# A change to a kernel

A Trainium2 kernel in raw Bass. Each change is traced through the code before it is run; then its result is given, and at the end why.

## The inputs

From the reference program:

~~~python
kernel_name = 'mk_decoder_preln_d2_seqx_r8_97f2d3'
~~~

The reference program's inputs, by name, type and shape:

~~~text
x: float32 [64, 128, 128]
ctx_1024: float32 [64, 77, 128]
mask_Bx1x1xS2_bk0: bool [64, 1, 1, 77]
L0_attn_Wq: float32 [8, 128, 16]
L0_attn_bq: float32 [8, 16]
L0_attn_Wk: float32 [8, 128, 16]
L0_attn_bk: float32 [8, 16]
L0_attn_Wv: float32 [8, 128, 16]
L0_attn_bv: float32 [8, 16]
L0_attn_Wc2q: float32 [8, 16, 8]
L0_attn_bc2q: float32 [8, 8]
L0_attn_Wo: float32 [128, 128]
L0_attn_bo: float32 [128]
L0_attn_g1: float32 [128]
L0_attn_beta1: float32 [128]
L0_attn_g2: float32 [128]
L0_attn_beta2: float32 [128]
L0_attn_W1: float32 [128, 512]
L0_attn_b1: float32 [512]
L0_attn_Wm: float32 [512, 8]
L0_attn_bm: float32 [8]
L0_attn_Wqo: float32 [8, 512]
L0_attn_bqo: float32 [512]
L0_attn_W2: float32 [512, 128]
L0_attn_b2: float32 [128]
L0_xattn_Wq: float32 [128, 128]
L0_xattn_bq: float32 [128]
L0_xattn_Wk: float32 [128, 128]
L0_xattn_bk: float32 [128]
L0_xattn_Wv: float32 [128, 128]
L0_xattn_bv: float32 [128]
L0_xattn_Wo: float32 [128, 128]
L0_xattn_bo: float32 [128]
L0_ffn_router_w: float32 [8, 128]
L0_ffn_gate_w: float32 [8, 352, 128]
L0_ffn_up_w: float32 [8, 352, 128]
L0_ffn_down_w: float32 [8, 128, 352]
L1_attn_wq_w: float32 [128, 128]
L1_attn_wq_b: float32 [128]
L1_attn_wk_w: float32 [128, 128]
L1_attn_wk_b: float32 [128]
L1_attn_wv_w: float32 [128, 128]
L1_attn_wv_b: float32 [128]
L1_attn_wo_w: float32 [128, 128]
L1_attn_wo_b: float32 [128]
L1_xattn_Wq: float32 [128, 128]
L1_xattn_bq: float32 [128]
L1_xattn_Wk: float32 [128, 128]
L1_xattn_bk: float32 [128]
L1_xattn_Wv: float32 [128, 128]
L1_xattn_bv: float32 [128]
L1_xattn_Wc: float32 [128, 128]
L1_xattn_bc: float32 [128]
L1_ffn_w1: float32 [512, 128]
L1_ffn_b1: float32 [512]
L1_ffn_w2: float32 [128, 512]
L1_ffn_b2: float32 [128]
~~~

## The kernel

This version passes the check below. Parts that the changes do not touch are left out, as marked.

~~~python
import math
from contextlib import ExitStack
import numpy as np
import concourse.bass as bass
from concourse import mybir
F32 = mybir.dt.float32
BF16 = mybir.dt.bfloat16
ALU = mybir.AluOpType
ACT = mybir.ActivationFunctionType
AX = mybir.AxisListType
P = 128
D = 128
S = 128
GB = 4
T = GB * S
LN_EPS = 1e-5
H16, HD8 = 16, 8
TERMS = 6
ROWS = HD8 * TERMS
HALF = 64
MASKED = -(2.0 ** 100)
def wait(eng, sem, value):
    if isinstance(value, int) and value <= 0:
        return
    eng.wait_ge(sem, value)
def wait_apart(eng, sem, value, waits_met):
# ... lines 27 to 37 stand in the diff
                iteration(3 * r + (first + j), (first + j) % 3)
    else:
        for g in range(first, first + 3 * rounds):
            iteration(g, g % 3)
    for g in range(first + 3 * rounds, n_groups + after):
# ... lines 43 to 48 stand in the diff
    NK = GB * TK
    chunks = [(0, 6), (6, 12), (12, 16)] if cross else [(0, 4), (4, 8), (8, 12), (12, 16)]
    NCH = len(chunks)
    PAIRS = H16 // 2
    ctx = ExitStack()
    with ctx:
        def sb(n, shape, dt=F32):
            return ctx.enter_context(nc.sbuf_tensor(f"{name}_{n}", shape, dt))
        def ps(n, shape):
            return ctx.enter_context(nc.psum_tensor(f"{name}_{n}", shape, F32))
        def sem(n):
            return nc.alloc_semaphore(f"{name}_{n}")
        wq, wk, wv, wo = (sb(n, [D, D]) for n in ("wq", "wk", "wv", "wo"))
        bq, bk = sb("bq", [D, 1]), sb("bk", [D, 1])
        bqs = sb("bqs", [D, 1])
# ... lines 64 to 69 stand in the diff
        rstd = sb("rstd", [P, GB])
        xn = sb("xn", [P, GB, D])
        xnT = sb("xnT", [D, T])
        qf, kf = sb("qf", [D, T]), sb("kf", [D, NK])
        r1q, r1k = sb("r1q", [D, T]), sb("r1k", [D, NK])
        q3, k3 = sb("q3", [D, 3, T], BF16), sb("k3", [D, 3, NK], BF16)
        V9 = sb("V9", [P, 3, GB, H16, HD8 + 1])
        negm = sb("negm", [P, 2, H16, GB])
        mT = sb("mT", [GB * H16, 2, S], BF16)
        PR = sb("PR", [P, GB, H16, S])
        rs = sb("rs", [P, 2, H16])
# ... lines 81 to 87 stand in the diff
        if mask == "given":
            mask_u8 = sb("mask_u8", [1, n_groups * NK], mybir.dt.uint8)
            mask_bf = sb("mask_bf", [1, n_groups * NK], BF16)
# ... lines 91 to 101 stand in the diff
        pool_set = sem("pool_set")
        setup = sem("setup")
        ones_in = sem("ones_in")
        ctx_in = sem("ctx_in")
        bn_done, stats, var_ready, rstd_ready, xn_ready = (sem(n) for n in ("bn_done", "stats", "var_ready", "rstd_ready", "xn_ready"))
        xnT_ps, xnT_sb, cT_ps, cT_sb = (sem(n) for n in ("xnT_ps", "xnT_sb", "cT_ps", "cT_sb"))
        q_ps, q_sb, k_ps, k_sb, v_ps, v_sb = (sem(n) for n in ("q_ps", "q_sb", "k_ps", "k_sb", "v_ps", "v_sb"))
        q_split, k_split, q_written, k_written, q_stacked, k_stacked = (sem(n) for n in ("q_split", "k_split", "q_written", "k_written", "q_stacked", "k_stacked"))
        mask_row = sem("mask_row")
        s1_ps, s1_max = sem("s1_ps"), sem("s1_max")
        m_ps, m_sb, m_written, m_stacked = (sem(n) for n in ("m_ps", "m_sb", "m_written", "m_stacked"))
        s2_ps, p_sb = sem("s2_ps"), sem("p_sb")
        o_ps, o_rs, o_sb, oT_ps, oT_sb, y_ps, x_biased, x_out = (sem(n) for n in ("o_ps", "o_rs", "o_sb", "oT_ps", "oT_sb", "y_ps", "x_biased", "x_out"))
        N_WEIGHTS = 8
        N_SETUP = 5 if mask == "given" else 4
        Q_READS = 4
        K_READS = 4 if mask else 2
        with nc.Block() as block:
            @block.sync
            def _(sp):
                for dst, src in ((wq, w["wq"]), (wk, w["wk"]), (wv, w["wv"]), (wo, w["wo"]), (bq, w["bq"]), (bk, w["bk"])):
                    sp.dma_start(dst[:, :], src).then_inc(weights_in, 16)
                for dst, src in ((bv, w["bv"]), (bo, w["bo"])):
                    sp.dma_start(dst[:, :], src.broadcast_to([P, D])).then_inc(weights_in, 16)
# ... lines 126 to 174 stand in the diff
                nc.gpsimd.memset(eps[:, :], LN_EPS).then_inc(pool_set, 1)
                nc.gpsimd.memset(zero2[:, :], 0.0).then_inc(setup, 1)
                wait(pool, pool_set, 2)
                if mask == "given":
                    wait(pool, ones_in, 16)
                    nc.gpsimd.tensor_scalar(mask_bf[:, :], mask_u8[:, :], MASKED, 0.0, ALU.mult, ALU.add).then_inc(setup, 1)
                wait(pool, weights_in, 16 * N_WEIGHTS)
                def split(first, full, rest, parts, done, g):
                    wait(pool, first, 2 * g + 2)
                    nc.gpsimd.tensor_tensor(rest[:, :], full[:, :], parts[:, 0, :], ALU.subtract).then_inc(done, 1)
                    nc.gpsimd.tensor_tensor(parts[:, 1, :], full[:, :], parts[:, 0, :], ALU.subtract).then_inc(done, 1)
# ... lines 186 to 193 stand in the diff
                        wait(pool, stats, a + 1)
                        nc.gpsimd.tensor_tensor(vare[:, :], mv[:, :, 1], eps[:, :], ALU.add).then_inc(var_ready, 1)
                        wait(pool, var_ready, a + 1)
                        nc.gpsimd.tensor_tensor(rstd[:, :], vare[:, :], minus_half[:, :], ALU.pow).then_inc(rstd_ready, 1)
                    if does(g, 0, n_groups):
# ... lines 199 to 208 stand in the diff
                scale = 1.0 / math.sqrt(HD8)
                nc.scalar.activation(bqs[:, :], bq[:, :], ACT.Copy, scale=scale).then_inc(setup, 1)
                wait(act, setup, N_SETUP)
                def exps(g, b):
                    for h in range(2):
                        n = 8 * g + 2 * b + h
                        wait(act, s2_ps, n + 1)
                        if h == 0 and b % 2 == 0:
# ... lines 217 to 242 stand in the diff
                        nc.scalar.activation(k3[:, 0, :], mB[:, 0:NK], ACT.Identity, bias=bk[:, 0:1], scale=1.0).then_inc(k_sb, 1)
                        nc.scalar.activation(kf[:, :], mB[:, 0:NK], ACT.Identity, bias=bk[:, 0:1], scale=1.0).then_inc(k_sb, 1)
# ... lines 245 to 254 stand in the diff
                nc.vector.memset(V9[:, :, :, :, HD8:HD8 + 1], 1.0).then_inc(setup, 1)
                wait(dve, weights_in, 16 * N_WEIGHTS)
                def maxima(g, b):
                    for c, (h0, h1) in enumerate(chunks):
                        n = NCH * (GB * g + b) + c
                        wait(dve, s1_ps, n + 1)
                        if b == 0 and c == 0:
                            wait(dve, m_ps, g)
                        nc.vector.tensor_reduce(negm[:, 0, h0:h1, b],
                                                s1[(NCH * b + c) % 2][:, 0:(h1 - h0) * TK].rearrange("p (h t) -> p h t", t=TK),
                                                axis=AX.X, op=ALU.max, negate=True).then_inc(s1_max, 1)
                def heads_out(g, j):
# ... lines 267 to 273 stand in the diff
                    nc.vector.tensor_tensor(On[:, 2 * j:2 * j + 2, :, :].rearrange("p b h e -> p (b h) e"),
                                            bank[:, :, :, 0:HD8].rearrange("p b h e -> p (b h) e"),
# ... lines 276 to 297 stand in the diff
                        for b in range(GB):
# ... lines 299 to 308 stand in the diff
                        wait(dve, m_ps, g + 2)
                        wait(dve, m_written, 32 * (g + 1))
                        nc.vector.tensor_copy(mT[:, 0, :], mA[0:GB * H16, 0:S]).then_inc(m_sb, 1)
                        wait(dve, m_sb, 2 * (g + 1) + 1)
# ... lines 313 to 331 stand in the diff
                wait(pe, weights_in, 16 * N_WEIGHTS)
                wait(pe, setup, N_SETUP)
                def scores_rows(g, k, b):
                    if b == 0:
                        wait(pe, q_stacked, 16 * Q_READS * (g + 1))
                        wait(pe, k_stacked, 16 * K_READS * (g + 1))
                    for c, (h0, h1) in enumerate(chunks):
                        n = NCH * (GB * g + b) + c
                        wait(pe, s1_max, n - 1)
                        for h in range(h0, h1):
                            last = nc.tensor.matmul(s1[(NCH * b + c) % 2][:, (h - h0) * TK:(h - h0 + 1) * TK],
                                                    QST[:, k, h, b * S:(b + 1) * S], KST[:, k, h // 2, b * TK:(b + 1) * TK],
                                                    start=True, stop=True)
                        last.then_inc(s1_ps, 1)
                def scores_keys(g, k, b):
                    if b == 0:
                        wait(pe, m_stacked, 32 * (g + 1))
                    for h in range(2):
                        n = 8 * g + 2 * b + h
                        wait(pe, p_sb, n - 1)
                        for j in range(4):
                            pair = 4 * h + j
                            last = nc.tensor.matmul(s2[h][0:TK, 2 * j:2 * j + 2, :], KST[:, k, pair, b * TK:(b + 1) * TK],
                                                    QST[:, k, 2 * pair:2 * pair + 2, b * S:(b + 1) * S], start=True, stop=True)
                        last.then_inc(s2_ps, 1)
                def values(g, k, j):
                    bank = (mA if j == 0 else mB)[:, 0:2 * H16 * (HD8 + 1)].rearrange("p (b h e) -> p b h e", b=2, h=H16)
                    wait(pe, v_sb, g + 1)
                    for b in range(2):
                        bb = 2 * j + b
                        wait(pe, p_sb, 8 * g + 2 * bb + 2)
                        for h in range(H16):
# ... lines 364 to 377 stand in the diff
                        if isinstance(g, int) and g < 1:
                            wait(pe, q_sb, 2 * a)
                            wait(pe, m_sb, 2 * (g + 1))
# ... lines 381 to 444 stand in the diff
QMAX = 127.0
CLIP = 1e-5
def ternary_ffn(nc, env, n_groups, w):
    x, ident = env["x"], env["ident"]
    ctx = ExitStack()
    with ctx:
        def sb(n, shape, dt=F32):
            return ctx.enter_context(nc.sbuf_tensor(f"ffn_{n}", shape, dt))
        def ps(n, shape, dt=F32):
            return ctx.enter_context(nc.psum_tensor(f"ffn_{n}", shape, dt))
# ... lines 455 to 465 left out
        stat6 = sb("stat6", [P, GB, 6])
# ... lines 467 to 472 left out
        vare2, spare = sb("vare2", [P, GB]), sb("spare", [P, 1])
        out1, out2 = sb("out1", [P, 3, GB]), sb("out2", [P, 3, GB])
        big1, int1 = sb("big1", [P, GB, D]), sb("int1", [P, GB, D], BF16)
        int1T = sb("int1T", [D, 3, T], BF16)
# ... lines 477 to 482 left out
        xT_bank = ps("xT", [P, T], BF16)
# ... lines 484 to 488 left out
        bn_done, stats, var_ready, rstd_ready, xn_done, q1_ready, r1_ready, chain1, int1_ready, xT_ps, xT_sb = (
            sem(n) for n in ("bn_done", "stats", "var_ready", "rstd_ready", "xn_done", "q1_ready", "r1_ready", "chain1", "int1_ready", "xT_ps", "xT_sb"))
# ... lines 491 to 493 left out
        t_ps, t_sb, y_ps, x_biased, x_out = (sem(n) for n in ("t_ps", "t_sb", "y_ps", "x_biased", "x_out"))
        with nc.Block() as block:
            @block.sync
            def _(sp):
                sp.dma_start(w1f[:, :], w["w1"]).then_inc(weights_in, 16)
                sp.dma_start(w2f[:, :, :], w["w2"].rearrange("(c p) n -> p c n", p=P)).then_inc(weights_in, 16)
                sp.dma_start(b1[:, :], w["b1"].broadcast_to([P, FF])).then_inc(weights_in, 16)
                sp.dma_start(b2[:, :], w["b2"].broadcast_to([P, D])).then_inc(weights_in, 16)
                wait(sp, weights_in, 64)
            @block.gpsimd
            def _(pool):
# ... lines 505 to 508 left out
                def iteration(g, k):
# ... lines 510 to 524 left out
                    if does(g, 0, n_groups):
                        wait(pool, xn_done, g + 1)
                        xg = x[:, bass.ds(GB * g, GB), :]
# ... lines 528 to 538 left out
            def _(act):
                wait(act, weights_in, 64)
                def iteration(g, k):
                    a, b = g + 2, g + 1
                    A, B, C = does(g, 2, n_groups), does(g, 1, n_groups), does(g, 0, n_groups)
# ... lines 544 to 567 left out
            def _(dve):
# ... lines 569 to 597 left out
                def iteration(g, k):
                    a, b, ka, kb = g + 2, g + 1, (k + 2) % 3, (k + 1) % 3
                    A, B, C = does(g, 2, n_groups), does(g, 1, n_groups), does(g, 0, n_groups)
# ... lines 601 to 623 left out
                    if A:
                        wait(dve, rstd_ready, a + 1)
                        for j in range(GB):
                            last = nc.vector.tensor_scalar(xn[:, j, :], x[:, bass.ds(GB * a + j, 1), :].rearrange("p o c -> p (o c)"),
# ... lines 628 to 632 left out
                        factors(r1_ready, m1, r1, a1, i1, f1, out1, ka, 0, chain1, a)
                        for j in range(GB):
                            last = nc.vector.tensor_scalar(big1[:, j, :], xn[:, j, :], f1[:, j:j + 1], MAGIC, ALU.mult, ALU.add)
# ... lines 636 to 639 left out
                    if B:
                        wait(dve, max2, b + 1)
                        factors(r2_ready, m2, r2, a2, i2, f2, out2, kb, 1, chain2, b)
                        for j in range(GB):
                            last = nc.vector.tensor_scalar(big2[:, j, :], hid[:, j, :], f2[:, j:j + 1], MAGIC, ALU.mult, ALU.add)
# ... lines 645 to 647 left out
                        nc.vector.tensor_scalar(int2[:, kb, :, :], big2[:, :, :], MAGIC, QMAX, ALU.subtract, ALU.min).then_inc(int2_ready, 1)
                    if C:
                        wait(dve, x_biased, g + 1)
                        wait(dve, y_ps, GB * g + GB)
                        for j in range(GB):
                            xj = x[:, bass.ds(GB * g + j, 1), :].rearrange("p o c -> p (o c)")
                            last = nc.vector.scalar_tensor_tensor(xj, y_bank[:, j, :], out2[:, k, j:j + 1], xj, ALU.mult, ALU.add)
                        last.then_inc(x_out, 1)
                groups_loop(dve, n_groups, iteration)
                wait(dve, x_out, n_groups)
            @block.tensor
            def _(pe):
# ... lines 660 to 664 left out
                def iteration(g, k):
                    a, b, ka, kb = g + 2, g + 1, (k + 2) % 3, (k + 1) % 3
                    A, B, C = does(g, 2, n_groups), does(g, 1, n_groups), does(g, 0, n_groups)
                    for j in range(GB):
                        if B:
# ... lines 670 to 672 left out
                            nc.tensor.matmul(h_bank[j % 2][:, :], int1T[:, kb, j * S:(j + 1) * S], w1i[:, :], start=True, stop=True).then_inc(h_ps, 1)
                        if C:
# ... lines 675 to 681 left out
                            if j == 0:
                                wait(pe, x_out, g)
                            for c in range(FCH):
                                last = nc.tensor.matmul(y_bank[:, j, :], int2T[:, j % 2, c * P:(c + 1) * P], w2i[:, c, :], start=(c == 0), stop=(c == FCH - 1))
                            last.then_inc(y_ps, 1)
                    if A:
                        wait(pe, int1_ready, a + 1)
                        wait(pe, xT_sb, a)
                        for j in range(GB):
# ... lines 691 to 700 stand in the diff
    ctx = ExitStack()
    with ctx:
        def sb(n, shape, dt=F32):
            return ctx.enter_context(nc.sbuf_tensor(f"comp_{n}", shape, dt))
# ... lines 705 to 716 left out
        with nc.Block() as block:
            @block.sync
            def _(sp):
# ... lines 720 to 722 left out
                for dst, src in ((b1, q["b1"]), (bqo, q["bqo"])):
                    for c in range(CH):
                        sp.dma_start(dst[:, c:c + 1], src[c * P:(c + 1) * P].unsqueeze(1)).then_inc(loaded, 16)
                sp.dma_start(bm[:, :], q["bm"].unsqueeze(0).broadcast_to([P, NQ])).then_inc(loaded, 16)
                sp.dma_start(b2[:, :], q["b2"].unsqueeze(0).broadcast_to([P, D])).then_inc(loaded, 16)
# ... lines 728 to 735 left out
            def _(dve):
                nc.vector.memset(env["w_out"][:, :, :], 0.0).then_inc(zeroed, 1)
                wait(dve, loaded, 16 * 17)
                nc.vector.tensor_copy(b1w[:, :, :], b1[:, :].unsqueeze(2).broadcast_to([P, CH, P])).then_inc(spread, 1)
                nc.vector.tensor_copy(bqow[:, :, :], bqo[:, :].unsqueeze(2).broadcast_to([P, CH, P])).then_inc(spread, 1)
                wait(dve, product, 4)
                nc.vector.tensor_copy(env["w_in"][:, :], banks[0][:, 0:NQ]).then_inc(read, 1)
                nc.vector.tensor_tensor(env["b_in"][:, :], banks[1][:, 0:NQ], bm[:, :], ALU.add).then_inc(read, 1)
                nc.vector.tensor_tensor(env["b_out"][:, :], banks[3][:, 0:D], b2[:, :], ALU.add).then_inc(read, 1)
# ... lines 745 to 755 left out
def quantum_block(nc, env, n_groups, q):
    x, ident = env["x"], env["ident"]
    H, HD, NQ = 8, 16, 8
# ... lines 759 to 763 left out
    with ctx:
        def sb(n, shape, dt=F32):
            return ctx.enter_context(nc.sbuf_tensor(f"a0_{n}", shape, dt))
        def ps(n, shape):
            return ctx.enter_context(nc.psum_tensor(f"a0_{n}", shape, F32))
# ... lines 769 to 771 left out
        env.update(w_in=sb("w_in", [D, NQ]), b_in=sb("b_in", [P, NQ]), w_out=sb("w_out", [P, GB, D]), b_out=sb("b_out", [P, D]))
        quantum_composites(nc, env, q)
        wq, wk, wv, wo, wc, blocks = (sb(n, [D, D]) for n in ("wq", "wk", "wv", "wo", "wc", "blocks"))
        bq, bk, bc = sb("bq", [D, 1]), sb("bk", [D, 1]), sb("bc", [D, 1])
        bv, bo, g1, beta1, g2, beta2 = (sb(n, [P, D]) for n in ("bv", "bo", "g1", "beta1", "g2", "beta2"))
# ... lines 777 to 781 left out
        xnT = sb("xnT", [D, T])
# ... lines 783 to 791 left out
        oT, resid, r, x1, x1b, x1T, y, yh = (sb(n, [P, GB, D]) for n in ("oT", "resid", "r", "x1", "x1b", "x1T", "y", "yh"))
# ... lines 793 to 796 left out
        pt_b, o_b, mA, mB = ps("pt_b", [P, 4, S]), ps("o_b", [P, GB, H, HD]), ps("mA", [P, 512]), ps("mB", [P, 512])
# ... lines 798 to 809 left out
        N = n_groups
        def loop(eng, iteration):
            groups_loop(eng, N, iteration, after=2)
        with nc.Block() as block:
            @block.sync
            def _(sp):
# ... lines 816 to 828 left out
                def iteration(g, k):
                    a, b, ka, kb = g + 2, g + 1, (k + 2) % 3, (k + 1) % 3
# ... lines 831 to 856 left out
                nc.vector.tensor_copy(spare[:, :], norm["stat6"][:, 0, 0:1])
# ... lines 858 to 864 left out
            spare = sb("spare", [P, 1])
            @block.gpsimd
            def _(pool):
# ... lines 868 to 880 left out
                def iteration(g, k):
                    a, d, e, ka = g + 2, g - 1, g - 2, (k + 2) % 3
# ... lines 883 to 900 left out
                    if does(g, -2, N):
# ... lines 902 to 906 left out
                        xg = x[:, bass.ds(GB * e, GB), :]
# ... lines 908 to 918 left out
            def _(act):
# ... lines 920 to 927 left out
                def iteration(g, k):
                    a, b, d, e, ka = g + 2, g + 1, g - 1, g - 2, (k + 2) % 3
                    A, B, C, DD, E = (does(g, s, N) for s in (2, 1, 0, -1, -2))
# ... lines 931 to 1000 left out
            def _(dve):
# ... lines 1002 to 1025 left out
                def iteration(g, k):
                    a, b, d, e, ka = g + 2, g + 1, g - 1, g - 2, (k + 2) % 3
                    A, B, C, DD, E = (does(g, s, N) for s in (2, 1, 0, -1, -2))
# ... lines 1029 to 1034 left out
                        nc.vector.tensor_copy(spare[:, :], norms[0]["stat6"][:, 0, 0:1])
# ... lines 1036 to 1121 left out
            def _(pe):
# ... lines 1123 to 1152 left out
                def iteration(g, k):
                    a, b, d, e, ka, kb = g + 2, g + 1, g - 1, g - 2, (k + 2) % 3, (k + 1) % 3
                    A, B, C, DD, E = (does(g, s, N) for s in (2, 1, 0, -1, -2))
# ... lines 1156 to 1242 left out
EXPERTS, INNER = 8, 352
def experts(nc, env, n_groups, w):
    x, ident = env["x"], env["ident"]
# ... lines 1246 to 1249 left out
    N = n_groups
    ctx = ExitStack()
    with ctx:
        def sb(n, shape, dt=F32):
            return ctx.enter_context(nc.sbuf_tensor(f"moe_{n}", shape, dt))
        def ps(n, shape, dt=F32):
            return ctx.enter_context(nc.psum_tensor(f"moe_{n}", shape, dt))
# ... lines 1257 to 1264 left out
        stat6, mv, vare, rstd, spare = sb("stat6", [P, GB, 6]), sb("mv", [P, GB, 2]), sb("vare", [P, GB]), sb("rstd", [P, GB]), sb("spare", [P, 1])
        xn = sb("xn", [P, GB, D])
        xnT = sb("xnT", [D, 3, T])
        top, score, first = sb("top", [P, GB]), sb("score", [P, GB, EXPERTS]), sb("first", [P, GB])
# ... lines 1269 to 1276 left out
        weights_in, consts, bn_done, stats, var_ready, rstd_ready, xn_ready = (
            sem(n) for n in ("weights_in", "consts", "bn_done", "stats", "var_ready", "rstd_ready", "xn_ready"))
        xnT_ps, xnT_sb, logits_ps, top_sb, score_sb, first_sb, chosen_sb, chosen_ps, chosenT_sb = (
            sem(n) for n in ("xnT_ps", "xnT_sb", "logits_ps", "top_sb", "score_sb", "first_sb", "chosen_sb", "chosen_ps", "chosenT_sb"))
        pick_ps, mine_sb, g_ps, u_ps, gated_sb, hid_sb, d_ps, yT_sb, y_ps, x_out = (
            sem(n) for n in ("pick_ps", "mine_sb", "g_ps", "u_ps", "gated_sb", "hid_sb", "d_ps", "yT_sb", "y_ps", "x_out"))
        N_WEIGHTS = 3 + CH
        with nc.Block() as block:
# ... lines 1285 to 1308 left out
            def _(act):
                wait(act, weights_in, 16 * N_WEIGHTS)
                def iteration(g, k):
                    a, ka = g + 1, (k + 1) % 3
                    A, B = does(g, 1, N), does(g, 0, N)
# ... lines 1314 to 1334 left out
            def _(dve):
# ... lines 1336 to 1342 left out
                def iteration(g, k):
                    a, ka = g + 1, (k + 1) % 3
                    A, B = does(g, 1, N), does(g, 0, N)
# ... lines 1346 to 1395 left out
            def _(pe):
# ... lines 1397 to 1408 left out
                def iteration(g, k):
                    a, ka = g + 1, (k + 1) % 3
                    A, B = does(g, 1, N), does(g, 0, N)
# ... lines 1412 to 1454 left out
    x, ident = env["x"], env["ident"]
# ... lines 1456 to 1474 left out
    QST, KST = env["QST"], env["KST"]
# ... lines 1476 to 1513 left out
def plain_phase(nc, env, n_groups, name, a, names, cross, mask):
    wq, bq, wk, bk, wv, bv, wo, bo = names
# ... lines 1516 to 1521 left out
    with ctx:
        env = dict(env)
        env["QST"] = ctx.enter_context(nc.sbuf_tensor(f"{name}_QST", [P, 3, H16, T], BF16))
        env["KST"] = ctx.enter_context(nc.sbuf_tensor(f"{name}_KST", [P, 3, H16 // 2, T], BF16))
# ... lines 1526 to 1532 left out
            "ident": ctx.enter_context(nc.sbuf_tensor("ident", [P, P], F32)),
        }
        n_groups = n_seqs // GB
# ... lines 1536 to 1584 left out
~~~

## The check

Each version is built for the chip and then run in the instruction-level simulator with its race detector on. The run must end, and the outputs must be finite and agree with the reference within bounds. A version can fail by a data race, a semaphore race, a deadlock, NaN or inf, wrong values, a read of memory that it has not written, or a refusal by the build. The simulator fills memory that was never written with NaN and refuses most reads of bytes that still belong to an earlier tile.

## Change 1, to the kernel above

~~~diff
--- before.py
+++ after.py
@@ -27,11 +27,11 @@
     wait(eng, sem, value)
     if not isinstance(value, int):
         eng.sem_inc(waits_met, 1)
-def groups_loop(eng, n_groups, iteration, after=0):
-    first = 3 if after else 2
-    for g in range(-2, first):
+def groups_loop(eng, n_groups, iteration, ahead=2, after=0):
+    first = max(2, 1 + after)
+    for g in range(-ahead, first):
         iteration(g, g % 3)
-    rounds = (n_groups - 2 - first) // 3
+    rounds = max(0, (n_groups - ahead - first) // 3)
     if rounds > 1:
         with eng.Fori(0, rounds) as r:
             for j in range(3):
@@ -43,6 +43,10 @@
         iteration(g, g % 3)
 def does(g, ahead, n_groups):
     return not isinstance(g, int) or 0 <= g + ahead < n_groups
+def before(g, ahead, n_groups):
+    return min(max(g + ahead, 0), n_groups) if isinstance(g, int) else g + ahead
+def through(g, ahead, n_groups):
+    return before(g + 1, ahead, n_groups)
 def plain_attention(nc, env, name, n_groups, cross, w, mask):
     x, ident, QST, KST = env["x"], env["ident"], env["QST"], env["KST"]
     TK = 77 if cross else S
@@ -64,6 +68,7 @@
         bv, bo = sb("bv", [P, D]), sb("bo", [P, D])
         stat6 = sb("stat6", [P, GB, 6])
         mv = sb("mv", [P, GB, 2])
+        spare = sb("spare", [P, 1])
         vare = sb("vare", [P, GB])
         minus_half = sb("minus_half", [P, GB])
         eps = sb("eps", [P, GB])
@@ -81,7 +86,7 @@
         On = sb("On", [P, GB, H16, HD8])
         oT = sb("oT", [D, T])
         zero2 = sb("zero2", [2, T], BF16)
-        mrow = sb("mrow", [1, T], BF16) if mask == "zero_key" else None
+        mrow = sb("mrow", [1, 3, T], BF16) if mask == "zero_key" else None
         if cross:
             cx = sb("cx", [TK, GB, D])
             cT = sb("cT", [D, NK])
@@ -91,11 +96,11 @@
         s1 = [ps(f"s1{i}", [P, 512]) for i in range(2)]
         s2 = [ps(f"s2{i}", [P, 8, S]) for i in range(2)]
         mA, mB = ps("mA", [P, 512]), ps("mB", [P, 512])
-        Dq = nc.dram_tensor(f"{name}_Dq", [D, TERMS, T], BF16, kind="Internal").ap()
-        Dk = nc.dram_tensor(f"{name}_Dk", [D, TERMS, NK], BF16, kind="Internal").ap()
+        Dq = [nc.dram_tensor(f"{name}_Dq{i}", [D, TERMS, T], BF16, kind="Internal").ap() for i in range(3)]
+        Dk = [nc.dram_tensor(f"{name}_Dk{i}", [D, TERMS, NK], BF16, kind="Internal").ap() for i in range(3)]
         Dm = nc.dram_tensor(f"{name}_Dm", [H16, 2, GB, S], BF16, kind="Internal").ap()
-        Dq_rows = Dq.rearrange("(g p i) r n -> p (i r) g n", p=2, i=HD8)
-        Dk_rows = Dk.rearrange("(g p i) r n -> p (i r) g n", p=2, i=HD8)
+        Dq_rows = [t.rearrange("(g p i) r n -> p (i r) g n", p=2, i=HD8) for t in Dq]
+        Dk_rows = [t.rearrange("(g p i) r n -> p (i r) g n", p=2, i=HD8) for t in Dk]
         Dm_rows = Dm.rearrange("(g p) j b s -> p j g (b s)", p=2)
         weights_in = sem("weights_in")
         sp_waits_met = sem("sp_waits_met")
@@ -126,49 +131,49 @@
                 if mask == "given":
                     sp.dma_start(mask_u8[:, :], w["mask"]).then_inc(ones_in, 16)
                 def iteration(g, k):
-                    a, ka, kb = g + 2, (k + 2) % 3, (k + 1) % 3
+                    a, r, b, ka, kr, kb = g + 3, g + 2, g + 1, k, (k + 2) % 3, (k + 1) % 3
                     if does(g, 2, n_groups):
-                        wait_apart(sp, q_split, 3 * a + 3, sp_waits_met)
-                        sp.dma_start(Dq[:, 0:3, :], q3[:, 0:1, :].broadcast_to([D, 3, T])).then_inc(q_written, 16)
-                        sp.dma_start(Dq[:, 3:5, :], q3[:, 1:2, :].broadcast_to([D, 2, T])).then_inc(q_written, 16)
-                        sp.dma_start(Dq[:, 5:6, :], q3[:, 2:3, :]).then_inc(q_written, 16)
+                        wait_apart(sp, s2_ps, 8 * g, sp_waits_met)
+                        wait_apart(sp, q_stacked, 16 * Q_READS * r, sp_waits_met)
+                        wait_apart(sp, q_written, 48 * r + 48, sp_waits_met)
+                        for p in range(2):
+                            row = HALF * p
+                            sp.dma_start(QST[row:row + ROWS, kr, p::2, :], Dq_rows[kr][p]).then_inc(q_stacked, 16)
+                            sp.dma_start(QST[row + ROWS:row + ROWS + 2, kr, p::2, :],
+                                         zero2[:, :].unsqueeze(1).broadcast_to([2, PAIRS, T])).then_inc(q_stacked, 16)
+                        wait_apart(sp, k_stacked, 16 * K_READS * r, sp_waits_met)
+                        wait_apart(sp, k_written, 48 * r + 48, sp_waits_met)
+                        if mask == "zero_key":
+                            wait_apart(sp, mask_row, r + 1, sp_waits_met)
+                        for p in range(2):
+                            row = HALF * p
+                            sp.dma_start(KST[row:row + ROWS, kr, :, 0:NK], Dk_rows[kr][p]).then_inc(k_stacked, 16)
+                            if mask:
+                                src = mrow[:, kr, :] if mask == "zero_key" else mask_bf[:, bass.ds(NK * r, NK)]
+                                sp.dma_start(KST[row + ROWS + 2:row + ROWS + 3, kr, :, 0:NK],
+                                             src.unsqueeze(1).broadcast_to([1, PAIRS, NK])).then_inc(k_stacked, 16)
                     if does(g, 1, n_groups):
-                        wait_apart(sp, m_sb, 2 * (g + 1) + 2, sp_waits_met)
+                        wait_apart(sp, m_sb, 2 * b + 2, sp_waits_met)
                         for j in range(2):
                             sp.dma_start(Dm[:, j, :, :], mT[:, j, :]).then_inc(m_written, 16)
-                    if does(g, 2, n_groups):
-                        wait_apart(sp, s2_ps, 8 * g, sp_waits_met)
-                        wait_apart(sp, q_stacked, 16 * Q_READS * a, sp_waits_met)
-                        wait_apart(sp, q_written, 48 * a + 48, sp_waits_met)
+                        wait_apart(sp, m_stacked, 32 * b, sp_waits_met)
+                        wait_apart(sp, m_written, 32 * b + 32, sp_waits_met)
                         for p in range(2):
-                            r = HALF * p
-                            sp.dma_start(QST[r:r + ROWS, ka, p::2, :], Dq_rows[p]).then_inc(q_stacked, 16)
-                            sp.dma_start(QST[r + ROWS:r + ROWS + 2, ka, p::2, :],
-                                         zero2[:, :].unsqueeze(1).broadcast_to([2, PAIRS, T])).then_inc(q_stacked, 16)
-                    if does(g, 1, n_groups):
-                        wait_apart(sp, m_stacked, 32 * (g + 1), sp_waits_met)
-                        wait_apart(sp, m_written, 32 * (g + 1) + 32, sp_waits_met)
-                        for p in range(2):
-                            r = HALF * p + ROWS
-                            sp.dma_start(QST[r:r + 2, kb, p::2, :], Dm_rows[p]).then_inc(m_stacked, 16)
-                    if does(g, 2, n_groups):
+                            row = HALF * p + ROWS
+                            sp.dma_start(QST[row:row + 2, kb, p::2, :], Dm_rows[p]).then_inc(m_stacked, 16)
+                    if does(g, 3, n_groups):
+                        wait_apart(sp, q_split, 3 * a + 3, sp_waits_met)
+                        wait_apart(sp, q_stacked, 16 * Q_READS * (a - 2), sp_waits_met)
+                        sp.dma_start(Dq[ka][:, 0:3, :], q3[:, 0:1, :].broadcast_to([D, 3, T])).then_inc(q_written, 16)
+                        sp.dma_start(Dq[ka][:, 3:5, :], q3[:, 1:2, :].broadcast_to([D, 2, T])).then_inc(q_written, 16)
+                        sp.dma_start(Dq[ka][:, 5:6, :], q3[:, 2:3, :]).then_inc(q_written, 16)
                         wait_apart(sp, k_split, 3 * a + 3, sp_waits_met)
-                        sp.dma_start(Dk[:, 0:3, :], k3[:, 0:3, :]).then_inc(k_written, 16)
-                        sp.dma_start(Dk[:, 3:5, :], k3[:, 0:2, :]).then_inc(k_written, 16)
-                        sp.dma_start(Dk[:, 5:6, :], k3[:, 0:1, :]).then_inc(k_written, 16)
-                        if mask == "zero_key":
-                            wait_apart(sp, mask_row, a + 1, sp_waits_met)
-                        wait_apart(sp, k_stacked, 16 * K_READS * a, sp_waits_met)
-                        wait_apart(sp, k_written, 48 * a + 48, sp_waits_met)
-                        for p in range(2):
-                            r = HALF * p
-                            sp.dma_start(KST[r:r + ROWS, ka, :, 0:NK], Dk_rows[p]).then_inc(k_stacked, 16)
-                            if mask:
-                                src = mrow[:, :] if mask == "zero_key" else mask_bf[:, bass.ds(NK * a, NK)]
-                                sp.dma_start(KST[r + ROWS + 2:r + ROWS + 3, ka, :, 0:NK],
-                                             src.unsqueeze(1).broadcast_to([1, PAIRS, NK])).then_inc(k_stacked, 16)
+                        wait_apart(sp, k_stacked, 16 * K_READS * (a - 2), sp_waits_met)
+                        sp.dma_start(Dk[ka][:, 0:3, :], k3[:, 0:3, :]).then_inc(k_written, 16)
+                        sp.dma_start(Dk[ka][:, 3:5, :], k3[:, 0:2, :]).then_inc(k_written, 16)
+                        sp.dma_start(Dk[ka][:, 5:6, :], k3[:, 0:1, :]).then_inc(k_written, 16)
                 wait(sp, setup, N_SETUP)
-                groups_loop(sp, n_groups, iteration)
+                groups_loop(sp, n_groups, iteration, ahead=3, after=1)
             @block.gpsimd
             def _(pool):
                 nc.gpsimd.memset(minus_half[:, :], -0.5).then_inc(pool_set, 1)
@@ -186,8 +191,8 @@
                     wait(pool, done, 3 * g + 2)
                     nc.gpsimd.tensor_tensor(parts[:, 2, :], rest[:, :], parts[:, 1, :], ALU.subtract).then_inc(done, 1)
                 def iteration(g, k):
-                    a = g + 2
-                    if does(g, 2, n_groups):
+                    a = g + 3
+                    if does(g, 3, n_groups):
                         if cross:
                             wait(pool, cT_ps, a)
                             pool.dma_start(cx[:, :, :], w["context"][bass.ds(GB * a, GB), :, :].rearrange("b t c -> t b c")).then_inc(ctx_in, 16)
@@ -199,10 +204,10 @@
                         wait(pool, xn_ready, g + 1)
                         xg = x[:, bass.ds(GB * g, GB), :]
                         nc.gpsimd.tensor_tensor(xg, xg, bo[:, :].unsqueeze(1).broadcast_to([P, GB, D]), ALU.add).then_inc(x_biased, 1)
-                    if does(g, 2, n_groups):
+                    if does(g, 3, n_groups):
                         split(q_sb, qf, r1q, q3, q_split, a)
                         split(k_sb, kf, r1k, k3, k_split, a)
-                groups_loop(pool, n_groups, iteration)
+                groups_loop(pool, n_groups, iteration, ahead=3, after=1)
             @block.scalar
             def _(act):
                 wait(act, weights_in, 16 * N_WEIGHTS)
@@ -217,26 +222,30 @@
                             wait(act, o_ps, 2 * g - 1 + b // 2)
                         nc.scalar.activation(PR[0:TK, b, 8 * h:8 * h + 8, :], s2[h][0:TK, :, :], ACT.Exp).then_inc(p_sb, 1)
                 def iteration(g, k):
-                    a = g + 2
-                    A, C = does(g, 2, n_groups), does(g, 0, n_groups)
-                    if C:
-                        exps(g, 0)
+                    a = g + 3
+                    A, C, OUT = does(g, 3, n_groups), does(g, 0, n_groups), does(g, -1, n_groups)
+                    if OUT:
+                        wait(act, oT_ps, g)
+                        wait(act, y_ps, g - 1)
+                        nc.scalar.activation(oT[:, :], mA[:, :], ACT.Copy).then_inc(oT_sb, 1)
                     if A:
                         wait(act, xnT_ps, a + 1)
                         wait(act, v_ps if not cross else q_ps, a)
                         nc.scalar.activation(xnT[:, :], mA[:, :], ACT.Copy).then_inc(xnT_sb, 1)
-                        if cross:
-                            wait(act, cT_ps, a + 1)
-                            wait(act, v_ps, a)
-                            nc.scalar.activation(cT[:, :], mB[:, 0:NK], ACT.Copy).then_inc(cT_sb, 1)
+                    if C:
+                        exps(g, 0)
+                    if A and cross:
+                        wait(act, cT_ps, a + 1)
+                        wait(act, v_ps, a)
+                        nc.scalar.activation(cT[:, :], mB[:, 0:NK], ACT.Copy).then_inc(cT_sb, 1)
+                    if C:
+                        exps(g, 1)
+                    if A:
                         wait(act, q_ps, a + 1)
                         wait(act, q_split, 3 * a)
                         wait(act, q_written, 48 * a)
                         nc.scalar.activation(q3[:, 0, :], mA[:, :], ACT.Identity, bias=bqs[:, 0:1], scale=scale).then_inc(q_sb, 1)
                         nc.scalar.activation(qf[:, :], mA[:, :], ACT.Identity, bias=bqs[:, 0:1], scale=scale).then_inc(q_sb, 1)
-                    if C:
-                        exps(g, 1)
-                    if A:
                         wait(act, k_ps, a + 1)
                         wait(act, k_split, 3 * a)
                         wait(act, k_written, 48 * a)
@@ -245,10 +254,7 @@
                     if C:
                         exps(g, 2)
                         exps(g, 3)
-                        wait(act, oT_ps, g + 1)
-                        wait(act, y_ps, g)
-                        nc.scalar.activation(oT[:, :], mA[:, :], ACT.Copy).then_inc(oT_sb, 1)
-                groups_loop(act, n_groups, iteration)
+                groups_loop(act, n_groups, iteration, ahead=3, after=1)
             @block.vector
             def _(dve):
                 nc.vector.memset(negm[:, 1, :, :], 0.0).then_inc(setup, 1)
@@ -267,7 +273,8 @@
                     bank = (mA if j == 0 else mB)[:, 0:2 * H16 * (HD8 + 1)].rearrange("p (b h e) -> p b h e", b=2, h=H16)
                     n = 2 * g + j
                     wait(dve, o_ps, n + 1)
-                    wait(dve, oT_ps, g)
+                    if j == 0:
+                        wait(dve, oT_ps, g)
                     wait(dve, o_sb, n)
                     nc.vector.reciprocal(rs[:, :, :], bank[:, :, :, HD8]).then_inc(o_rs, 1)
                     wait(dve, o_rs, n + 1)
@@ -276,22 +283,32 @@
                                             rs[:, :, :].rearrange("p b h -> p (b h)").unsqueeze(2).broadcast_to([P, 2 * H16, HD8]),
                                             ALU.mult).then_inc(o_sb, 1)
                 def iteration(g, k):
-                    a, ka = g + 2, (k + 2) % 3
-                    A, B, C = does(g, 2, n_groups), does(g, 1, n_groups), does(g, 0, n_groups)
-                    if A:
+                    a, r, ka, kr = g + 3, g + 2, k, (k + 2) % 3
+                    A, R, B, C, OUT = (does(g, stage, n_groups) for stage in (3, 2, 1, 0, -1))
+                    if A:
+                        wait(dve, stats, a)
                         for b in range(GB):
                             last = nc.vector.bn_stats(stat6[:, b, :], x[:, bass.ds(GB * a + b, 1), :].rearrange("p o c -> p (o c)"))
                         last.then_inc(bn_done, 1)
                         wait(dve, bn_done, a + 1)
                         wait(dve, rstd_ready, a)
-                    if B:
-                        maxima(g + 1, 0)
-                    if A:
+                        nc.vector.tensor_copy(spare[:, :], stat6[:, 0, 0:1])
                         for b in range(GB):
                             last = nc.vector.bn_aggr(mv[:, b, :], stat6[:, b, :])
                         last.then_inc(stats, 1)
                     if B:
+                        maxima(g + 1, 0)
+                    if OUT:
+                        heads_out(g - 1, 1)
+                    if B:
                         maxima(g + 1, 1)
+                    if R:
+                        wait(dve, v_ps, r + 1)
+                        wait(dve, o_ps, 2 * g)
+                        nc.vector.tensor_tensor(V9[0:TK, kr, :, :, 0:HD8],
+                                                mB[0:TK, :].rearrange("p (b h e) -> p b h e", b=GB, h=H16),
+                                                bv[0:TK, :].rearrange("p (h e) -> p h e", h=H16).unsqueeze(1).broadcast_to([TK, GB, H16, HD8]),
+                                                ALU.add).then_inc(v_sb, 1)
                     if A:
                         wait(dve, rstd_ready, a + 1)
                         wait(dve, xnT_ps, a)
@@ -299,10 +316,15 @@
                             last = nc.vector.tensor_scalar(xn[:, b, :], x[:, bass.ds(GB * a + b, 1), :].rearrange("p o c -> p (o c)"),
                                                            mv[:, b, 0:1], rstd[:, b:b + 1], ALU.subtract, ALU.mult)
                         last.then_inc(xn_ready, 1)
+                    if OUT:
+                        wait(dve, y_ps, g)
+                        wait(dve, x_biased, g)
+                        xg = x[:, bass.ds(GB * (g - 1), GB), :]
+                        nc.vector.tensor_tensor(xg, mB[:, :].rearrange("p (b c) -> p b c", b=GB), xg, ALU.add).then_inc(x_out, 1)
                     if A and mask == "zero_key":
                         wait(dve, xnT_sb, a + 1)
-                        wait(dve, k_stacked, 16 * K_READS * a)
-                        nc.vector.tensor_scalar(mrow[:, :], xnT[0:1, :], 0.0, MASKED, ALU.is_equal, ALU.mult).then_inc(mask_row, 1)
+                        wait(dve, k_stacked, 16 * K_READS * (a - 2))
+                        nc.vector.tensor_scalar(mrow[:, ka, :], xnT[0:1, :], 0.0, MASKED, ALU.is_equal, ALU.mult).then_inc(mask_row, 1)
                     if B:
                         maxima(g + 1, 2)
                         maxima(g + 1, 3)
@@ -313,19 +335,7 @@
                         nc.vector.tensor_tensor(mT[:, 1, :], mA[0:GB * H16, 0:S], mT[:, 0, :], ALU.subtract).then_inc(m_sb, 1)
                     if C:
                         heads_out(g, 0)
-                    if A:
-                        wait(dve, v_ps, a + 1)
-                        nc.vector.tensor_tensor(V9[0:TK, ka, :, :, 0:HD8],
-                                                mB[0:TK, :].rearrange("p (b h e) -> p b h e", b=GB, h=H16),
-                                                bv[0:TK, :].rearrange("p (h e) -> p h e", h=H16).unsqueeze(1).broadcast_to([TK, GB, H16, HD8]),
-                                                ALU.add).then_inc(v_sb, 1)
-                    if C:
-                        heads_out(g, 1)
-                        wait(dve, y_ps, g + 1)
-                        wait(dve, x_biased, g + 1)
-                        xg = x[:, bass.ds(GB * g, GB), :]
-                        nc.vector.tensor_tensor(xg, mB[:, :].rearrange("p (b c) -> p b c", b=GB), xg, ALU.add).then_inc(x_out, 1)
-                groups_loop(dve, n_groups, iteration)
+                groups_loop(dve, n_groups, iteration, ahead=3, after=1)
                 wait(dve, x_out, n_groups)
             @block.tensor
             def _(pe):
@@ -364,14 +374,33 @@
                             last = nc.tensor.matmul(bank[:, b, h, :], PR[0:TK, bb, h, :], V9[0:TK, k, bb, h, :], start=True, stop=True)
                     last.then_inc(o_ps, 1)
                 def iteration(g, k):
-                    a, ka, kb = g + 2, (k + 2) % 3, (k + 1) % 3
-                    A, B, C = does(g, 2, n_groups), does(g, 1, n_groups), does(g, 0, n_groups)
+                    a, r, kr, kb = g + 3, g + 2, (k + 2) % 3, (k + 1) % 3
+                    A, R, B, C, OUT = (does(g, stage, n_groups) for stage in (3, 2, 1, 0, -1))
                     if B:
                         scores_rows(g + 1, kb, 0)
-                    if C:
-                        scores_keys(g, k, 0)
+                    wait(pe, k_sb, 2 * before(g, 3, n_groups))
+                    wait(pe, x_out, before(g, -1, n_groups))
+                    if OUT:
+                        values(g - 1, kr, 1)
                     if B:
                         scores_rows(g + 1, kb, 1)
+                    if OUT:
+                        wait(pe, o_sb, 2 * g)
+                        for b in range(GB):
+                            last = nc.tensor.transpose(mA[:, b * S:(b + 1) * S], On[:, b, :, :].rearrange("p h e -> p (h e)"), ident[:, :])
+                        last.then_inc(oT_ps, 1)
+                    if R:
+                        src = cT if cross else xnT
+                        wait(pe, o_sb, 2 * g)
+                        for b in range(GB):
+                            last = nc.tensor.matmul(mB[0:TK, b * D:(b + 1) * D], src[:, b * TK:(b + 1) * TK], wv[:, :], start=True, stop=True)
+                        last.then_inc(v_ps, 1)
+                    if OUT:
+                        wait(pe, oT_sb, g)
+                        wait(pe, v_sb, through(g, 2, n_groups))
+                        for b in range(GB):
+                            last = nc.tensor.matmul(mB[:, b * D:(b + 1) * D], oT[:, b * S:(b + 1) * S], wo[:, :], start=True, stop=True)
+                        last.then_inc(y_ps, 1)
                     if A:
                         wait(pe, xn_ready, a + 1)
                         wait(pe, oT_sb, g)
@@ -381,64 +410,42 @@
                         for b in range(GB):
                             last = nc.tensor.transpose(mA[:, b * S:(b + 1) * S], xn[:, b, :], ident[:, :])
                         last.then_inc(xnT_ps, 1)
+                    if C:
+                        scores_keys(g, k, 0)
+                    if A:
+                        wait(pe, x_out, g)
+                        wait(pe, v_sb, r + 1)
                         if cross:
                             wait(pe, ctx_in, 16 * (a + 1))
-                            wait(pe, x_out, g)
-                            if isinstance(g, int) and g < 1:
-                                wait(pe, v_sb, a)
                             for b in range(GB):
                                 last = nc.tensor.transpose(mB[:, b * TK:(b + 1) * TK], cx[:, b, :], ident[0:TK, 0:TK])
                             last.then_inc(cT_ps, 1)
-                    if A:
-                        wait(pe, xnT_sb, a + 1)
-                        nc.tensor.matmul(mA[:, :], wq[:, :], xnT[:, :], start=True, stop=True).then_inc(q_ps, 1)
                     if B:
                         scores_rows(g + 1, kb, 2)
                     if C:
                         scores_keys(g, k, 1)
                     if A:
+                        wait(pe, xnT_sb, a + 1)
+                        nc.tensor.matmul(mA[:, :], wq[:, :], xnT[:, :], start=True, stop=True).then_inc(q_ps, 1)
+                    if B:
+                        scores_rows(g + 1, kb, 3)
+                    if A:
                         if cross:
                             wait(pe, cT_sb, a + 1)
-                        else:
-                            wait(pe, x_out, g)
-                            if isinstance(g, int) and g < 1:
-                                wait(pe, v_sb, a)
                         nc.tensor.matmul(mB[:, 0:NK], wk[:, :], (cT if cross else xnT)[:, :], start=True, stop=True).then_inc(k_ps, 1)
                     if B:
-                        scores_rows(g + 1, kb, 3)
                         if A:
                             wait(pe, q_sb, 2 * a + 2)
+                        wait(pe, oT_sb, g)
                         wait(pe, s1_max, NCH * GB * (g + 2))
                         nc.tensor.transpose(mA[:, 0:S], negm[:, :, :, :].rearrange("p r h b -> p (r h b)"), ident[:, :]).then_inc(m_ps, 1)
                     if C:
-                        if B:
-                            wait(pe, m_sb, 2 * (g + 1) + 2)
-                        else:
-                            wait(pe, oT_sb, g)
+                        scores_keys(g, k, 2)
+                        wait(pe, m_sb, 2 * through(g, 1, n_groups))
+                        wait(pe, oT_sb, g)
                         values(g, k, 0)
-                        scores_keys(g, k, 2)
-                    if A:
-                        wait(pe, k_sb, 2 * a + 2)
-                        src = cT if cross else xnT
-                        for b in range(GB):
-                            last = nc.tensor.matmul(mB[0:TK, b * D:(b + 1) * D], src[:, b * TK:(b + 1) * TK], wv[:, :], start=True, stop=True)
-                        last.then_inc(v_ps, 1)
-                    if C:
                         scores_keys(g, k, 3)
-                        if A:
-                            wait(pe, v_sb, a + 1)
-                        else:
-                            wait(pe, x_out, g)
-                        values(g, k, 1)
-                        wait(pe, o_sb, 2 * g + 2)
-                        for b in range(GB):
-                            last = nc.tensor.transpose(mA[:, b * S:(b + 1) * S], On[:, b, :, :].rearrange("p h e -> p (h e)"), ident[:, :])
-                        last.then_inc(oT_ps, 1)
-                        wait(pe, oT_sb, g + 1)
-                        for b in range(GB):
-                            last = nc.tensor.matmul(mB[:, b * D:(b + 1) * D], oT[:, b * S:(b + 1) * S], wo[:, :], start=True, stop=True)
-                        last.then_inc(y_ps, 1)
-                groups_loop(pe, n_groups, iteration)
+                groups_loop(pe, n_groups, iteration, ahead=3, after=1)
 MAGIC = 1.5 * 2.0 ** 23
 FF = 512
 FCH = FF // P
@@ -691,10 +698,6 @@
                             last = nc.tensor.transpose(xT_bank[:, j * S:(j + 1) * S], int1[:, j, :], identb[:, :])
                         last.then_inc(xT_ps, 1)
                 groups_loop(pe, n_groups, iteration)
-def before(g, ahead, n_groups):
-    return min(max(g + ahead, 0), n_groups) if isinstance(g, int) else g + ahead
-def through(g, ahead, n_groups):
-    return before(g + 1, ahead, n_groups)
 def quantum_composites(nc, env, q):
     QFF, NQ = 512, 8
     CH = QFF // P
~~~

### Trace

1. Hunks in order.
 - `groups_loop` gains `ahead`. `before`/`through` move up, and a `spare` tile is added.
 - `mrow` becomes `[1, 3, T]`. `Dq`/`Dk` become three DRAM tensors each, with `Dq_rows`/`Dk_rows` as lists.
 - SP: loads of QST/KST are for r=g+2, m rows for b=g+1, Dq/Dk writes for a=g+3.
 - Pool: statistics and splits shift to a=g+3.
 - ACT: the oT copy moves to the next iteration (`OUT`), and xnT/cT/q/k interleave with `exps`.
 - DVE: V9 is for r, `heads_out(g-1, 1)` and x_out come one iteration later.
 - PE: the same stages are reordered over banks mA and mB.

2. Loop bounds. With ahead=3, after=1, `first = max(2, 2)` = 2, so the unrolled trips are g=-3..1. Rounds = (n-5)//3, so the last looped g is at most n-4 and a=g+3 ≤ n-1; the first looped g is 2, so g-1=1. `does` returning True for symbolic g is therefore right. The tail ends at g=n, where only `OUT` is true. Default callers still get first=2, and after=2 gives 3, as before. k=g%3, and a has slot k, r and g-1 both slot (k+2)%3. Slots agree.

3. Do QST and KST get overwritten too early? At trip g, SP writes slot kr, last used by group g-1. `wait_apart(sp, s2_ps, 8 * g` needs all eight `scores_keys(g-1)` increments, which follow that group's row scores. `q_stacked 16*Q_READS*r` and its k twin ensure the preceding batch has fully landed, so DMA batches do not share a pending threshold. Closed.

4. Dq/Dk. At g=0, a=3 writes Dq[0], last read for group 0. `q_stacked ... (a - 2)` = 64 says group 0's four reads are complete; SP already waited for 128 at r=2, so group 2's increments in flight cannot confuse this lower threshold. Reads of Dq[kr] wait `q_written, 48 * r + 48`, which is also 48*a, so the next three writes begin with the earlier ones finished. ACT's `q_written, 48 * a` before rewriting q3 matches. Dk is identical with its own counts.

5. Dm is single. SP writes it after `m_sb, 2*b + 2`, but `m_stacked, 32 * b` comes only after that write. Could the previous group's read still be running? `m_sb` for g+1 follows the m transpose on PE; PE earlier in that trip ran `scores_keys(g, k, 0)`, which waits `m_stacked, 32 * (g + 1)`. That is 32*b. The order is transitive and the suspicion fails. The m rows also overwrite zero rows only after all maxima of g+1, hence after the row matmuls.

6. mrow[ka] is written after `K_READS*(a-2)*16`, so group a-3's read has landed. SP reads mrow[kr] after `mask_row, r + 1`, set in the previous trip. The slice `mrow[:, kr, :]` is [1, T], so the unsqueeze and broadcast still give [1, PAIRS, NK].

7. Bank mB at a middle trip g=2:
 - PE waits k_sb 10 (groups 0..4) and x_out 1, then `values(1, kr, 1)`.
 - DVE `heads_out(1, 1)` makes o_sb 4.
 - PE waits o_sb 4 and writes v for group 4; DVE makes v_sb 5.
 - PE waits `through(2, 2)`=5 and oT_sb 2, writes y; DVE makes x_out 2.
 - PE waits x_out 2 and v_sb 5, then writes cT or k; k also waits cT_sb in the cross case.
 - The next trip waits k_sb 12.
 Every reader is waited for. At g=-3, `v_sb, r+1` is 0 and skipped. At g=n, `through` clips to n and `before(n, 3)` to n.

8. Bank mA. The oT transposes wait `o_sb, 2 * g`, covering both halves of g-1, so the reader of `values(g-1, 0)` has finished. xnT transposes wait oT_sb g; for g<1 the retained q_sb 2a and m_sb 2(g+1) cover the early users. q waits xnT_sb, m waits q_sb when A and oT_sb g otherwise, and `values(g, k, 0)` waits `m_sb, 2 * through(g, 1)`. At g=n-1 that is 2n. No bank is shared with an unfinished ACT or DVE read.

9. Operand tiles.
 - V9[kr] is overwritten for r after `o_ps, 2 * g`, which includes `values(g-1, 1)`, the last reader of that slot.
 - xnT is overwritten after `v_ps, a`; v for a-1=r comes earlier in the same PE trip. Cross uses q_ps for xnT and v_ps for cT.
 - DVE's mrow read of xnT precedes the next xn_ready on DVE, which the next xnT transpose needs.
 - On: dropping the j=1 wait is safe because the j=0 call already waited oT_ps g.
 - PR rows 0,1 wait o_ps 2g-1 and rows 2,3 o_ps 2g, matching the moved values.
 - oT waits y_ps g-1.

10. Statistics. `wait(dve, stats, a)` protects stat6 from the previous aggregate. `spare` reads stat6 only after bn_done. This copy adds an instruction between write and read; its result has no reader. Pool's in-place bias for g waits xn_ready g+1, and x_out for g-1 waits x_biased g.

11. Deadlock. PE's third chunk of rows1 needs a DVE maximum placed after `heads_out(g-1, 1)`, whose `values` was issued earlier. y needs v_sb, whose DVE place follows maxima 1, already supplied. xnT needs xn, after V9. rows2 eventually needs maxima 2, behind mrow's `xnT_sb, a+1` and x_out; ACT copies xnT right after oT, with no exps in front. exps(g,0) needs keys0, whose m rows were sent in SP's preceding trip. Cross's cT copy comes after exps(g,0), as PE issues cT after keys0. m needs q_sb, which needs only q_split and q_written of the previous group. SP waits m_sb before q_split, yet m_sb needs no new Dq write. Pool's splits of a need q_sb and k_sb, neither depending on pool's next trip. No cycle.

12. Space: mrow grows by 2 KiB plus the small spare; the full total cannot be formed because n_seqs and other tiles are omitted. PSUM stays at eight banks. New operands on DVE and ACT keep the former kinds. SP's semaphore-count helper gains two calls per trip.

13. Forecast. No fault was found. The riskiest access is the Dm write ahead of its m_stacked wait, closed by `scores_keys`' `wait(pe, m_stacked, 32 * (g + 1))` before the m transpose. Remaining risk is the unseen SBUF total and left-out lines.

Verdict before the run: it passes the check (chance of passing: 85 in 100).

### Result

The version passed the check.

## Why change 1 passed

A near version failed with a data race:

~~~text
PsumBankConflict: PSUM bank conflict (core 0): PE WRITE(x0_mB) and the earlier DVE READ(x0_mB) both use PSUM bank 7, partitions 0-31, and nothing orders them: the earlier instruction is DVE instruction #1977 and engine PE is only synchronized with DVE instructions through #1976.
Prior Instruction I-9074 : DVE TensorTensor wait:S[x0_x_biased]>=15 out=[dt.float32@x_set+7168:[[8192, 128], [1, 512]]] in=[dt.float32@x0_mB_set:[[512, 128], [1, 512]], dt.float32@x_set+7168:[[8192, 128], [1, 512]]] op=AluOpType.add  update:S[x0_x_out]++1
[cut]
~~~

From that version to this one:

~~~diff
--- before.py
+++ after.py
@@ -380,5 +380,5 @@
                         scores_rows(g + 1, kb, 0)
                     wait(pe, k_sb, 2 * before(g, 3, n_groups))
-                    wait(pe, x_out, before(g, -2, n_groups))
+                    wait(pe, x_out, before(g, -1, n_groups))
                     if OUT:
                         values(g - 1, kr, 1)
~~~

The easiest place to break is bank mB in the drain. In trip g, DVE's x_out instruction reads y of group g-1 from mB. In trip g+1, PE's `values(g - 1, kr, 1)` writes mB again and needs x_out at g. `wait(pe, x_out, before(g, -1, n_groups))` asks for exactly that; the near version asked for one less.

The message's offset 7168 is 14 × 512, hence group 14, read in trip 15 (`x_biased>=15`). The row of 8192 gives 16 groups. PE's next mB write is then trip 16, `values(15, kr, 1)`; the named pair fits it, though the printed message does not quote the PE instruction. It needs x_out 15. `before(16, -2, 16)` gives 14, which does not cover #1977. Trip 15's `wait(pe, o_sb, 2 * g)` orders PE through the `heads_out(g - 1, 1)` product that DVE issues just before x_out, which fits #1976.

Earlier trips hide the slack: the A block's `wait(pe, x_out, g)` covers it, and once A ends, the `s1_max` wait of B, met by maxima that DVE issues after x_out, does. In trip 15 neither block runs. The deciding rule, that two engines may not touch one PSUM bank and partitions unordered, is in the Trainium skill's PSUM page and in the message.

On a chip. No chip run of this version is shown, and a pass in the simulator leaves that open.

The trace in hindsight. The forecast was right. Step 7 decided it: it follows x_out through mB and its numbers at g=2 recount correctly. It follows x_out only in a middle trip, and at g=n names only the clips of `through` and `before(n, 3)`; in the middle trip A's `wait(pe, x_out, g)` also guards the bank, so it did not test the drain in which the changed wait stands alone. Step 13 named Dm as riskiest instead.

Step 8, "oT_sb g otherwise": the m transpose waits oT_sb g always, A or not. Step 11, q_sb "needs only q_split and q_written of the previous group": it also waits `q_ps, a + 1`.

The result settles step 12's open SBUF total.

To carry over. When a pipeline stage is moved to the next trip, run the drain trips by hand: a reused PSUM bank may be guarded in middle trips by waits inside stages that no longer run, leaving one unconditional wait whose count must be exact.
